# A change to a kernel

A Trainium2 kernel in raw Bass. Each change is traced through the code before it is run; then its result is given, and at the end why.

## The inputs

The reference program's inputs, by name, type and shape:

~~~text
x: float32 [8, 512, 512]
ctx_768: float32 [8, 512, 384]
L0_xattn_Wv: float32 [256, 512]
L0_xattn_bv: float32 [256]
L0_xattn_Wt: float32 [256, 384]
L0_xattn_bt: float32 [256]
L0_ffn_w1: float32 [2048, 512]
L0_ffn_conv_w: float32 [2048, 1, 3]
L0_ffn_conv_b: float32 [2048]
L0_ffn_w2: float32 [512, 2048]
L1_xattn_w_q: float32 [512, 512]
L1_xattn_b_q: float32 [512]
L1_xattn_w_k: float32 [384, 512]
L1_xattn_b_k: float32 [512]
L1_xattn_w_v: float32 [384, 512]
L1_xattn_b_v: float32 [512]
L1_xattn_w_o: float32 [512, 512]
L1_xattn_b_o: float32 [512]
L1_ffn_W_r: float32 [512, 512]
L1_ffn_W_k: float32 [512, 512]
L1_ffn_W_v: float32 [512, 512]
L1_ffn_mu_r: float32 [512]
L1_ffn_mu_k: float32 [512]
~~~

## The kernel

This version passes the check below. Parts that the changes do not touch are left out, as marked.

~~~python
from contextlib import ExitStack
import numpy as np
import concourse.bass as bass
from concourse import mybir
F32 = mybir.dt.float32
F16 = mybir.dt.float16
BF16 = mybir.dt.bfloat16
ALU = mybir.AluOpType
ACT = mybir.ActivationFunctionType
AX = mybir.AxisListType
P = 128
B, S, D = 8, 512, 512
DC, H0, F = 384, 256, 2048
NH, DH = 16, 32
TT = S // P
KD, KC, KH, KF = D // P, DC // P, H0 // P, F // P
# ... lines 17 to 21 left out
MROW = 3 * DH
MS = 64.0
class Tally:
    def __init__(self, sem, per, by=1, credited=None):
        self.sem, self.per, self.by = sem, per, by
# ... lines 27 to 30 left out
    def wait(self, eng, b, k):
        n = self.count(b, k)
        if isinstance(n, int) and n <= 1:
            return
        eng.wait_ge(self.sem, n)
        if not isinstance(n, int) and eng.engine in (mybir.EngineType.Pool, mybir.EngineType.DVE, mybir.EngineType.SP):
            eng.nop(nofuse=True)
def program(nc, x_d, ctx_d, wv_d, bv_d, wt_d, bt_d, w1_d, cw_d, cb_d, w2_d,
            wq_d, bq_d, wk_d, bk_d, wvv_d, bvv_d, wo_d, bo_d, wr_d, wkk_d, wvo_d, mur_d, muk_d, out_d):
    with ExitStack() as ctx:
# ... lines 41 to 44 left out
        banks = [ctx.enter_context(nc.psum_tensor(f"bank{i}", [P, 512], F32)) for i in range(8)]
# ... lines 46 to 49 left out
        env.update(zz=sm("zz", [P, 2 * KD * (S + 1)], F16), cx=sm("cx", [P, 4 * KD * S], F16),
                   wq=sm("wq", [P, 2 * KD * D], F16), wkv=sm("wkv", [P, 4 * KC * D], F16),
                   mu=sm("mu", [P, 2 * KD]), omu=sm("omu", [P, 2 * KD]))
        rows_of = lambda x, lo, hi: x[:, lo * S:hi * S].rearrange("p (c s) -> p c s", s=S)
        zz, cx = env["zz"], env["cx"]
        env.update(rows_of=rows_of, zh=rows_of(zz, 0, KD), zl=rows_of(zz, KD, 2 * KD),
                   cf=cx[:, 0:2 * KC * S].bitcast(F32).rearrange("p (c s) -> p c s", s=S),
                   ch=rows_of(cx, 2 * KC, 3 * KC), cl=rows_of(cx, 3 * KC, 4 * KC),
                   z=env["wkv"][:, 0:2 * TT * D].bitcast(F32).rearrange("p (q d) -> p q d", d=D))
        with ExitStack() as ffn:
# ... lines 60 to 72 left out
            env.update(f_norm=norm_tools(dict(env, tile=f_tile), env["f"], f_sem, f_tally, parts=True))
# ... lines 74 to 83 left out
def norm_tools(env, a, sem, tally, load=None, parts=False):
# ... lines 85 to 123 left out
    if parts:
# ... lines 125 to 145 left out
def cosine_attention(env, x_d, ctx_d, wv_d, bv_d, wt_d, bt_d, raw, w1_d, w2_d, cw_d, cb_d):
    nc, X, tile, banks, ident, ones = (env[k] for k in ("nc", "X", "tile", "banks", "ident", "ones"))
    with ExitStack() as ctx:
        sb = lambda n, shape, dt=F32: ctx.enter_context(nc.sbuf_tensor("a_" + n, shape, dt))
        sem = lambda n: ctx.enter_context(nc.semaphore("a_" + n))
# ... lines 151 to 186 left out
        stats, moments, normalise, ln_p, chunk, ln_t, s_T, s_z, s_rstd = norm_tools(env, a, sem, tally, s_x, parts=True)
# ... lines 188 to 344 left out
        def _(e):
            def low(b, c):
                s_zh.wait(e, b, c + 1)
                e.tensor_tensor(zl[:, c, :], T[c][:, :], zh[:, c, :], ALU.subtract).then_inc(s_zl.sem, 1)
# ... lines 349 to 412 left out
            for c in range(KD):
                low(0, c)
            def step(b, last):
# ... lines 416 to 440 left out
                for c in range(KD):
                    if not last:
                        low(b + 1, c)
# ... lines 444 to 536 left out
def ternary_ffn(env, raw, w2_d, ctx_d, wq_d, wk_d):
    nc, X, banks, ident, ones = (env[k] for k in ("nc", "X", "banks", "ident", "ones"))
    tile = lambda b, q: env["tile"](0 if isinstance(b, int) and b == B else b, q)
    with ExitStack() as ctx:
        sb = lambda n, shape, dt=F32: ctx.enter_context(nc.sbuf_tensor("f_" + n, shape, dt))
        sem = lambda n: ctx.enter_context(nc.semaphore("f_" + n))
# ... lines 543 to 763 left out
        def _(e):
# ... lines 765 to 782 left out
            def low(b, odd, c, bank):
                s_zh.wait(e, b, c + 1)
                e.tensor_tensor(zl(odd, c), bank[:, :], zh(odd, c), ALU.subtract).then_inc(s_zl.sem, 1)
# ... lines 786 to 828 left out
            def step(b, odd, has_a, has_c, ahead, ahead2, extra=False):
                for j in range(KF):
# ... lines 831 to 857 left out
                    if ahead or extra:
                        for c in in_step(lambda c: (11, 11, 12, 12)[c] if c < KD else -1, j):
                            low(b + 1, 1 - odd, c, zbank(c))
# ... lines 861 to 971 left out
def softmax_attention(env, ctx_d, bq_d, bk_d, wv_d, bv_d, wo_d, bo_d, wr_d, wkk_d, mur_d, muk_d):
    nc, X, tile, banks, ident, ones = (env[k] for k in ("nc", "X", "tile", "banks", "ident", "ones"))
    UNITS = 4 * TT
    NSH = 12
# ... lines 976 to 989 left out
    PV_UNIT, DN_LATE = (6, 10, 14), 6
    END_BANK, END_UNITS = (6, 7, 2, 3), (3, 5, 9, 12)
    with ExitStack() as ctx:
        sb = lambda n, shape, dt=F32: ctx.enter_context(nc.sbuf_tensor("s_" + n, shape, dt))
        sem = lambda n: ctx.enter_context(nc.semaphore("s_" + n))
        credited = []
        tally = lambda n, per, by=1: Tally(sem(n), per, by, credited)
        z = sb("z", [P, TT, D])
        a = dict(st=sb("st", [P, TT, 6]), mv=sb("mv", [P, TT, 2]), ve=sb("ve", [P, TT]), rstd=sb("rstd", [P, TT]),
                 z=z)
        zz, cx, wq, wkv, mu, omu = (env[k] for k in ("zz", "cx", "wq", "wkv", "mu", "omu"))
        rows_of, zh, zl, cf, ch, cl = (env[k] for k in ("rows_of", "zh", "zl", "cf", "ch", "cl"))
        qkh, qkl = rows_of(cx, 4 * KC, 4 * KC + 2), rows_of(cx, 4 * KC + 2, 4 * KC + 4)
        part_w = lambda x, k, i: x[:, i * k * D:(i + 1) * k * D]
        wh = dict(q=part_w(wq, KD, 0), k=part_w(wkv, KC, 0), v=part_w(wkv, KC, 2), o=sb("woh", [P, KD * D], F16)[:, :])
        wl = dict(q=part_w(wq, KD, 1), k=part_w(wkv, KC, 1), v=part_w(wkv, KC, 3), o=sb("wol", [P, KD * D], F16)[:, :])
        bq, bk, bv, bo = sb("bq", [P, NG]), sb("bk", [P, NG]), sb("bv", [P, NG]), sb("bo", [P, D])
        qkf = sb("qkf", [P, S])
        QA, KA = sb("QA", [P, NG, 4, S], F16), sb("KA", [P, NG, 4, S], F16)
        V = sb("V", [P, NG, TT, 4 * DH])
        mx, mrow = sb("mx", [P, TT, 4]), sb("mrow", [4, S], F16)
        E = sb("E", [P, 12, S])
        AT = sb("AT", [P, 2, S])
        ath, atl = sb("ath", [P, NG, S], F16), sb("atl", [P, NG, S], F16)
        zf = zz[:, :].bitcast(F32).rearrange("p (c s) -> p c s", s=S + 1)
        xh, xl = rows_of(cx, 0, 2 * KD), rows_of(cx, 2 * KD, 4 * KD)
        flat = lambda x: x.rearrange("p m h s -> p (m h s)").bitcast(F32)
        raw_k, raw_r = flat(QA[:, 0:2, :, :]), flat(QA[:, 2:4, :, :])
        part = [flat(KA[:, 0:1, :, :])[:, k * S:(k + 1) * S] for k in range(2)]
        xf = [flat(KA[:, 1:2, :, :])[:, k * S:(k + 1) * S] for k in range(2)] + [qkf[:, :]]
        mixed_h = [(wq[:, 0:KD * D], wq[:, KD * D:]), (wkv[:, 0:KD * D], wkv[:, KD * D:2 * KD * D])]
        SC, MX, NUM, DEN, R6, R7 = banks[0:2], banks[2:4], banks[4], banks[5], banks[6], banks[7]
        s_hi, s_lo, s_b, s_c = (sem(n) for n in ("hi", "lo", "b", "c"))
        s_raw = [sem(f"raw{i}") for i in range(4)]
        s_cf = tally("cf", 1, 16)
        s_zh, s_zl, s_ch, s_cl = tally("zh", KD), tally("zl", KD), tally("ch", KC), tally("cl", 1)
        s_p, s_qkf, s_qkh, s_qkl = (tally(n, 2 * NG) for n in ("p", "qkf", "qkh", "qkl"))
        s_vp, s_V = tally("vp", NG), tally("V", NG)
        s_sh = [[tally(f"sh{n}{m}", NSH, 16) for n in "qk"] for m in range(NG)]
        s_mx, s_red = tally("mx", 16 * NG), tally("red", 16 * NG)
        s_mT, s_mrow = tally("mT", NG), tally("mrow", NG)
        s_md = [tally(f"md{m}", 1, 16) for m in range(NG)]
        s_sc, s_ex, s_pv = tally("sc", 16 * NG), tally("ex", 16 * NG), tally("pv", 16 * NG)
        s_sum, s_dn, s_av = tally("sum", 4 * NG), tally("dn", 8 * NG), tally("av", NG)
        s_rc, s_an = tally("rc", 4 * NG), tally("an", NG)
        s_ab, s_ah, s_al = (tally(n, NG) for n in ("ab", "ah", "al"))
        s_o, s_res, s_bo = tally("o", TT), tally("res", TT), tally("bo", TT)
        begun = len(credited)
        s_part, s_xf, s_xh, s_xl = (tally(n, 2 * KD) for n in ("part", "xf", "xh", "xl"))
        norm_env = dict(env, tile=lambda b, q: tile(0 if isinstance(b, int) and b == B else b, q))
        stats, moments, normalise, ln_p, chunk, ln_t, s_T, s_z, s_rstd = norm_tools(norm_env, a, sem, tally, parts=True)
        es = E[:, :, :].rearrange("p u s -> p (u s)")
        ws, wa, wvec = load_split([(d.rearrange("(c p) n -> p c n", p=P), st[:, o:o + k * D], wh[n][:, :], wl[n][:, :])
                                   for n, k, d, st, o in (("v", KC, wv_d, es, 0), ("o", KD, wo_d, es, KD * D))],
                                  s_raw, s_hi, s_lo)
        def group(b, m, ahead):
            return (b, m + ahead) if m + ahead < NG else (b + 1, m + ahead - NG)
        def steps(step, e, unrolled=False):
            def batch(b, first, last):
                for m in range(NG):
                    step(b, m, first, last)
            batch(0, True, False)
            if unrolled:
                for b in range(1, B - 1):
                    batch(b, False, False)
            else:
                batches(e, 1, B - 1, lambda b: batch(b, False, False))
            batch(B - 1, False, True)
        def what(b, m, first, last):
            return (None if last and m + 2 >= NG else group(b, m, 2),
                    None if last and m + 1 >= NG else group(b, m, 1),
                    (b, m - 1) if m else None if first else (b - 1, NG - 1))
        def stack(e, b, m, w):
            if w == 0:
                s_sc.wait(e, b, 16 * (m + 1) - 16 * NG)
            s_qkh.wait(e, b, 2 * m + w + 1)
            s_qkl.wait(e, b, 2 * m + w + 1)
            dst = (QA, KA)[w]
            parts = ((qkh, qkh, qkl), (qkh, qkl, qkh))[w]
            for i in range(3):
# ... lines 1070 to 1075 stand in the diff
        def _(e):
            def context(b):
                s_cl.wait(e, b, 0)
                e.dma_start(cf[:, :, :], (ctx_d[bass.ds(b * DC, DC), :]).rearrange("(c p) s -> p c s", p=P))\
                    .then_inc(s_cf.sem, 16)
            def step(b, m, first, last):
                proj = what(b, m, first, last)[0]
                if m == 0 and not last:
                    context(b + 1)
                if proj:
                    stack(e, *proj, 0)
                    stack(e, *proj, 1)
                if last and m == 2:
                    e.wait_ge(s_sc.sem, s_sc.count(b, 16 * 2))
                    e.wait_ge(s_raw[2], 32)
                    e.dma_start(raw_k.rearrange("p (c n) -> p c n", n=D), wkk_d.rearrange("(c p) n -> p c n", p=P))\
                        .then_inc(s_raw[2], 16)
            for dst, src in ((bq, bq_d), (bk, bk_d)):
                e.dma_start(dst[:, :], src).then_inc(s_b, 16)
            ws(e, (0,))
            stack(e, 0, 0, 0)
            for dst, src in ((bv, bv_d), (bo, bo_d)):
                e.dma_start(dst[:, :], src).then_inc(s_raw[3], 16)
            ws(e, (1,))
            stack(e, 0, 1, 0)
            stack(e, 0, 1, 1)
            e.dma_start(mu[:, 0:KD], muk_d).then_inc(s_raw[2], 16)
            e.dma_start(mu[:, KD:2 * KD], mur_d).then_inc(s_raw[2], 16)
            steps(step, e)
            e.wait_ge(s_sc.sem, s_sc.count(B - 1, 16 * NG))
            e.dma_start(raw_r.rearrange("p (c n) -> p c n", n=D), wr_d.rearrange("(c p) n -> p c n", p=P))\
                .then_inc(s_raw[3], 16)
        @block.gpsimd
        def _(e):
            def context(b):
                s_ch.wait(e, b, KC)
                e.tensor_tensor(cl[:, :, :], cf[:, :, :], ch[:, :, :], ALU.subtract).then_inc(s_cl.sem, 1)
            def low(b, m, w):
                s_sh[(m - 1) % NG][w].wait(e, b, NSH if m else 0)
                s_qkh.wait(e, b, 2 * m + w + 1)
                e.tensor_tensor(qkl[:, w, :], qkf[:, :], qkh[:, w, :], ALU.subtract).then_inc(s_qkl.sem, 1)
            def summed(b, m, p, i):
                into, other = (E[:, s + 2 * i:s + 2 * i + 2, :] for s in SLOT[2 * p:2 * p + 2])
                s_pv.wait(e, b, 16 * m + 8 * p + 4)
                s_ex.wait(e, b, 16 * m + 8 * p + 4 + 2 * i + 2)
                e.tensor_tensor(into, into, other, ALU.add).then_inc(s_sum.sem, 1)
            def divided(b, m):
                s_o.wait(e, b, 0)
                s_ah.wait(e, b, m + 1)
                e.tensor_tensor(atl[:, m, :], AT[:, m % 2, :], ath[:, m, :], ALU.subtract).then_inc(s_al.sem, 1)
            def mixed(i):
                s_vp.wait(e, B - 1, NG)
                for w in range(2):
                    s_sh[NG - 1][w].wait(e, B - 1, NSH)
                s_xh.wait(e, 0, i + 1)
                e.tensor_tensor(xl[:, i, :], xf[i % 3], xh[:, i, :], ALU.subtract).then_inc(s_xl.sem, 1)
            def step(b, m, first, last):
                proj, nxt, div = what(b, m, first, last)
                if proj:
                    if m == 2:
                        context(b + 1)
                    low(*proj, 0)
                    low(*proj, 1)
                if last and m == 1:
                    s_p.wait(e, b, 2 * NG - 1)
                    e.memset(zf[:, :, 0:1], 0.0).then_inc(s_c, 1)
                    e.wait_ge(s_raw[2], 32)
                    e.tensor_scalar(omu[:, :], mu[:, :], -1.0, 1.0, ALU.mult, ALU.add).then_inc(s_c, 1)
                summed(b, m, 0, 0)
                summed(b, m, 0, 1)
                if last and m == 3:
                    mixed(0)
                    mixed(1)
                if m == 2:
                    divided(b, 0)
                e.tensor_tensor(tile(b, m), tile(b, m), bo[:, :], ALU.add).then_inc(s_bo.sem, 1)
                if m == 0:
                    ln_p(e, b + 1)
                summed(b, m, 1, 0)
                summed(b, m, 1, 1)
                if div and m != 1:
                    divided(*div)
# ... lines 1158 to 1168 stand in the diff
            mixed(3)
            for q in range(TT):
                e.wait_ge(s_ah.sem, s_ah.count(B - 1, NG) + q)
                cols = slice(q * P, (q + 1) * P)
                e.tensor_tensor(atl[:, NG - 1, cols], AT[:, 1, cols], ath[:, NG - 1, cols], ALU.subtract)\
                    .then_inc(s_al.sem, 1)
        @block.scalar
        def _(e):
            def high(b, c, bank):
                s_p.wait(e, b, -1)
                s_T.wait(e, b, c + 1)
                e.activation(zh[:, c, :], bank[:, :], ACT.Copy).then_inc(s_zh.sem, 1)
            def context(b, c):
                s_cf.wait(e, b, 1)
                s_vp.wait(e, b, 0)
                e.activation(ch[:, c, :], cf[:, c, :], ACT.Copy).then_inc(s_ch.sem, 1)
            def queries(b, m, w):
                s_qkl.wait(e, b, 2 * m + w)
                s_p.wait(e, b, 2 * m + w + 1)
                e.activation(qkf[:, :], (R6, R7)[w][:, :], ACT.Identity, bias=(bq, bk)[w][:, m:m + 1],
                             scale=1 / WS).then_inc(s_qkf.sem, 1)
                s_sh[(m - 1) % NG][w].wait(e, b, NSH if m else 0)
                s_qkf.wait(e, b, 2 * m + w + 1)
                e.activation(qkh[:, w, :], qkf[:, :], ACT.Copy).then_inc(s_qkh.sem, 1)
            def values(b, m, bank=None):
                s_pv.wait(e, b, 16 * (m + 1) - 16 * NG)
                s_vp.wait(e, b, m + 1)
                e.activation(V[:, m, :, :], (bank or (R6, R7)[m == 3])[:, :].rearrange("p (t d) -> p t d", t=TT), ACT.Copy, scale=1 / WS)\
                    .then_inc(s_V.sem, 1)
            def exponential(b, m, u):
                k, h = divmod(u, 4)
                if k == 0:
                    s_dn.wait(e, b, 8 * m - 4)
                if k == 1:
                    s_sum.wait(e, b, 4 * m - 1 + h // 2)
                    s_pv.wait(e, b, 16 * m)
                if k == 2:
                    s_dn.wait(e, b, 8 * m)
                if k == 3:
                    s_sum.wait(e, b, 4 * m + 1 + h // 2)
                    s_pv.wait(e, b, 16 * m + 8)
                e.wait_ge(s_sc.sem, s_sc.count(b, 16 * m + u + 1))
                e.activation(E[:, SLOT[k] + h, :], SC[u % 2][:, :], ACT.Exp, scale=1.0 / float(np.sqrt(DH)))\
                    .then_inc(s_ex.sem, 1)
            def numerators(b, m):
                s_al.wait(e, b, m - 1)
                e.wait_ge(s_pv.sem, s_pv.count(b, 16 * (m + 1)))
                e.activation(AT[:, m % 2, :], NUM[:, :], ACT.Copy).then_inc(s_av.sem, 1)
            def divided(b, m):
                e.wait_ge(s_an.sem, s_an.count(b, m + 1))
                e.activation(AT[:, m % 2, :], AT[:, m % 2, :], ACT.Identity, bias=bv[:, m:m + 1]).then_inc(s_ab.sem, 1)
                s_o.wait(e, b, 0)
                s_ab.wait(e, b, m + 1)
                e.activation(ath[:, m, :], AT[:, m % 2, :], ACT.Copy).then_inc(s_ah.sem, 1)
            def rows(b, m):
                s_mT.wait(e, b, m + 1)
                s_md[(m - 1) % NG].wait(e, b, 1 if m else 0)
                e.activation(mrow[:, :], MX[0][0:4, :], ACT.Copy, scale=-1.0 / MS).then_inc(s_mrow.sem, 1)
                e.wait_ge(s_mrow.sem, s_mrow.count(b, m + 1))
                s_sc.wait(e, b, 16 * (m + 1) - 16 * NG)
                e.dma_start(QA[MROW:MROW + 1, m, :, :], mrow[0:4, :]).then_inc(s_md[m].sem, 16)
            def shifted(c):
                s_p.wait(e, B - 1, 2 * NG - 1)
                s_T.wait(e, B, c + 1)
                e.activation(zf[:, c, 1:S + 1], R7[:, :], ACT.Copy).then_inc(s_zh.sem, 1)
            def mix(i):
                if i < KD:
                    c = i
                    if i == 0:
                        e.wait_ge(s_sc.sem, s_sc.count(B - 1, 16 * 2))
                        e.wait_ge(s_c, 3)
                        s_vp.wait(e, B - 1, NG)
                    s_zh.wait(e, B, c + 1)
                    s_xf.wait(e, 0, max(i - 1, 0))
                    e.activation(part[i % 2], zf[:, c, 0:S], ACT.Copy, scale=omu[:, i:i + 1]).then_inc(s_part.sem, 1)
                if i:
                    s_xf.wait(e, 0, i)
                    e.activation(xh[:, i - 1, :], xf[(i - 1) % 3], ACT.Copy).then_inc(s_xh.sem, 1)
            def step(b, m, first, last):
                proj, nxt, div = what(b, m, first, last)
                if m == 2 and not last:
                    for c in range(KC):
                        context(b + 1, c)
                if proj:
                    queries(*proj, 0)
                if div and N_UNIT[m] < 0:
                    numerators(*div)
                for u in range(UNITS):
                    if u == UNITS - 1 and nxt:
                        rows(*nxt)
                    if m == 1 and u - 1 in T_UNITS:
                        if last:
                            shifted(T_UNITS.index(u - 1))
                        else:
                            high(b + 1, T_UNITS.index(u - 1), R7)
                    exponential(b, m, u)
                    if last and m == 3 and u in MIX_UNITS:
                        mix(MIX_UNITS.index(u))
                    if div and u == N_UNIT[m]:
                        numerators(*div)
                    if proj and u == K_UNITS[m][-1] + 1:
                        queries(*proj, 1)
                    if proj and u == min(V_UNITS[m][-1] + 1, UNITS - 1):
                        values(*proj)
                    if m == 2 and u == A_LATE:
                        divided(b, 0)
                    if div and m != 1 and u == A_UNIT:
                        divided(*div)
            e.wait_ge(s_b, 32)
# ... lines 1278 to 1288 stand in the diff
            e.wait_ge(s_lo, 2)
            e.wait_ge(s_raw[3], 32)
            steps(step, e, unrolled=True)
            numerators(B - 1, NG - 1)
            e.wait_ge(s_raw[3], 48)
            s_p.wait(e, B - 1, 2 * NG)
            s_vp.wait(e, B - 1, NG)
            e.activation(mixed_h[1][0], raw_r, ACT.Copy, scale=WS).then_inc(s_hi, 1)
            s_o.wait(e, B - 1, 0)
            for q in range(TT):
                cols = slice(q * P, (q + 1) * P)
                e.wait_ge(s_an.sem, s_an.count(B - 1, NG) + q)
                e.activation(AT[:, 1, cols], AT[:, 1, cols], ACT.Identity, bias=bv[:, NG - 1:NG]).then_inc(s_ab.sem, 1)
                e.wait_ge(s_ab.sem, s_ab.count(B - 1, NG) + q)
                e.activation(ath[:, NG - 1, cols], AT[:, 1, cols], ACT.Copy).then_inc(s_ah.sem, 1)
        @block.vector
        def _(e):
            def low(b, c, bank):
                s_zh.wait(e, b, c + 1)
                e.tensor_tensor(zl[:, c, :], bank[:, :], zh[:, c, :], ALU.subtract)\
                    .then_inc(s_zl.sem, 1)
            def maximum(b, m, k):
                h, q = divmod(k, TT)
                s_mT.wait(e, b, m)
                s_mx.wait(e, b, 16 * m + k + 1)
                e.tensor_reduce(mx[:, q, h:h + 1], MX[q % 2][:, :], AX.X, ALU.max).then_inc(s_red.sem, 1)
            def reciprocals(b, m, i):
                s_dn.wait(e, b, 8 * (m + 1))
                e.reciprocal(DEN[:, i * P:(i + 1) * P], DEN[:, i * P:(i + 1) * P]).then_inc(s_rc.sem, 1)
            def divide(b, m):
                s_av.wait(e, b, m + 1)
                s_rc.wait(e, b, 4 * (m + 1))
                e.tensor_tensor(AT[:, m % 2, :], AT[:, m % 2, :], DEN[:, :], ALU.mult).then_inc(s_an.sem, 1)
            def residual(b, q, bank=R6):
                s_bo.wait(e, b, q + 1)
                s_o.wait(e, b, q + 1)
                e.scalar_tensor_tensor(tile(b, q), bank[:, :], 1 / WS, tile(b, q), ALU.mult, ALU.add)\
                    .then_inc(s_res.sem, 1)
            def mix(i):
                s_part.wait(e, 0, i + 1)
                s_xl.wait(e, 0, max(i - 2, 0))
                if i == 2:
                    s_qkl.wait(e, B - 1, 2 * NG)
                e.scalar_tensor_tensor(xf[i % 3], zf[:, i % KD, 1:S + 1], mu[:, i:i + 1], part[i % 2],
                                       ALU.mult, ALU.add).then_inc(s_xf.sem, 1)
            def step(b, m, first, last):
                proj, nxt, div = what(b, m, first, last)
                if last and m == 0:
                    s_res.wait(e, 1, 0)
                if m == 2 and not first:
                    residual(b - 1, TT - 1)
                if nxt:
                    for k in range(MAX_AHEAD):
                        maximum(*nxt, k)
                for u in range(UNITS):
                    if m == 1 and not first and u in RESIDUAL:
                        residual(b - 1, RESIDUAL[u])
                    if m == 1 and not last and u - 1 in T_UNITS:
                        low(b + 1, T_UNITS.index(u - 1), R7)
                    if last and m == 3:
                        if u == 1:
                            e.wait_ge(s_raw[2], 48)
                            s_p.wait(e, b, 2 * NG - 1)
                            e.tensor_scalar(mixed_h[0][0], raw_k, WS, None, ALU.mult).then_inc(s_lo, 1)
                            e.wait_ge(s_lo, 3)
                            e.scalar_tensor_tensor(mixed_h[0][1], raw_k, WS, mixed_h[0][0], ALU.mult, ALU.subtract)\
                                .then_inc(s_lo, 1)
                        if u in XF_UNITS:
                            mix(XF_UNITS.index(u))
                    if nxt and u + MAX_AHEAD < UNITS:
                        maximum(*nxt, u + MAX_AHEAD)
                    if div:
                        for i in RC_UNITS[m].get(u, ()):
                            reciprocals(*div, i)
                    if div and u == AN_UNIT:
                        divide(*div)
                    if m == 0:
                        if u in STATS_UNITS:
                            stats(e, b + 1, STATS_UNITS.index(u))
                        if u == STATS_UNITS[-1]:
# ... lines 1369 to 1375 stand in the diff
            steps(step, e, unrolled=True)
            s_av.wait(e, B - 1, NG)
            for i in range(TT):
                cols = slice(i * P, (i + 1) * P)
                reciprocals(B - 1, NG - 1, i)
                e.wait_ge(s_rc.sem, s_rc.count(B - 1, 4 * (NG - 1) + i + 1))
                e.tensor_tensor(AT[:, 1, cols], AT[:, 1, cols], DEN[:, cols], ALU.mult).then_inc(s_an.sem, 1)
            e.wait_ge(s_hi, 3)
            s_p.wait(e, B - 1, 2 * NG)
            e.scalar_tensor_tensor(mixed_h[1][1], raw_r, WS, mixed_h[1][0], ALU.mult, ALU.subtract)\
                .then_inc(s_lo, 1)
            for q in range(TT):
                residual(B - 1, q, banks[END_BANK[q]])
        @block.tensor
        def _(e):
            reader = {}
            def take(i):
                t, b, k = reader[i]
                t.wait(e, b, k)
            def product(bank, wide_h, wide_l, tall_h, tall_l, c, n):
                e.matmul(bank, wide_h(c), tall_h(c), start=(c == 0), stop=False)
                e.matmul(bank, wide_h(c), tall_l(c), start=False, stop=False)
                return e.matmul(bank, wide_l(c), tall_h(c), start=False, stop=(c == n - 1))
            def queries(b, m, w, c):
                n, k, xh, xl = (("q", KD, zh, zl), ("k", KC, ch, cl))[w]
                if c == 0:
                    if m == 0:
                        (s_zl, s_cl)[w].wait(e, b, (KD, 1)[w])
                    if 6 + w in reader:
                        take(6 + w)
                    reader[6 + w] = (s_qkf, b, 2 * m + w + 1)
                cols = lambda x: lambda c: x[n][:, c * D + m * P:c * D + (m + 1) * P]
                last = product((R6, R7)[w][:, :], cols(wh), cols(wl), lambda c: xh[:, c, :], lambda c: xl[:, c, :], c, k)
                if c == k - 1:
                    last.then_inc(s_p.sem, 1)
            def values(b, m, t, i=None):
                begin = i is not None
                i = i if begin else 6 + (m == 3)
                if t == 0 and not begin:
                    take(i)
                    reader[i] = (s_V, b, m + 1)
                rows = lambda x: lambda c: x[:, c, t * P:(t + 1) * P]
                cols = lambda x: lambda c: x["v"][:, c * D + m * P:c * D + (m + 1) * P]
                for c in range(KC):
                    last = product(banks[i][:, t * P:(t + 1) * P], rows(ch), rows(cl), cols(wh), cols(wl), c, KC)
                if t == TT - 1:
                    last.then_inc(s_vp.sem, 1)
            def maximum(b, m, k):
                h, q = divmod(k, TT)
                if k == 0:
                    e.wait_ge(s_sh[m][0].sem, s_sh[m][0].count(b, NSH))
                    e.wait_ge(s_sh[m][1].sem, s_sh[m][1].count(b, NSH))
                    s_mrow.wait(e, b, m)
                s_red.wait(e, b, 16 * m + k - 1)
                e.matmul(MX[k % 2][:, :], QA[0:MROW, m, h, q * P:(q + 1) * P], KA[0:MROW, m, h, :],
                         start=True, stop=True).then_inc(s_mx.sem, 1)
            def rows(b, m):
                e.wait_ge(s_red.sem, s_red.count(b, 16 * (m + 1)))
                for q in range(TT):
                    last = e.transpose(MX[0][0:4, q * P:(q + 1) * P], mx[:, q, :], ident[:, :])
                last.then_inc(s_mT.sem, 1)
            def score(b, m, u):
                t, h = divmod(u, 4)
                if u == 0:
                    e.wait_ge(s_md[m].sem, s_md[m].count(b, 1))
                s_ex.wait(e, b, 16 * m + u - 1)
                e.matmul(SC[u % 2][:, :], KA[0:MROW + 1, m, h, t * P:(t + 1) * P], QA[0:MROW + 1, m, h, :],
                         start=True, stop=True).then_inc(s_sc.sem, 1)
            def attend(b, m, t):
                if t == 0:
                    s_av.wait(e, b, m)
                e.wait_ge(s_ex.sem, s_ex.count(b, 16 * m + 4 * t + 4))
                for h in range(4):
                    e.matmul(NUM[h * DH:(h + 1) * DH, :], V[:, m, t, h * DH:(h + 1) * DH], E[:, SLOT[t] + h, :],
                             start=(t == 0), stop=(t == TT - 1)).then_inc(s_pv.sem, 1)
            def denominators(b, m, p):
                if p == 0:
                    s_an.wait(e, b, m)
                e.wait_ge(s_sum.sem, s_sum.count(b, 4 * m + 2 * p + 2))
                for h in range(4):
                    e.matmul(DEN[h * DH:(h + 1) * DH, :], ones[:, 0:DH], E[:, SLOT[2 * p] + h, :], start=(p == 0), stop=(p == 1))\
                        .then_inc(s_dn.sem, 1)
            def transposed(b, c, end=False):
                if c == 0:
                    s_z.wait(e, b, TT)
                take(7)
                chunk(e, b, c, R7)
                reader[7] = (s_zh if end else s_zl, b, c + 1)
            def output(b, q, c, i=6, end=False):
                if end:
                    e.wait_ge(s_al.sem, s_al.count(b, c + 1) + (q if c == NG - 1 else 0))
                elif c == 0 and q == 0:
                    s_al.wait(e, b, NG)
                if c == 0:
                    if i == 2:
                        s_mrow.wait(e, b, NG)
                    elif i == 3:
                        e.wait_ge(s_red.sem, s_red.count(b, 16 * NG))
                    else:
                        take(i)
                    reader[i] = (s_res, b, q + 1)
                rows = lambda x: lambda c: x[:, c, q * P:(q + 1) * P]
                cols = lambda x: lambda c: x["o"][:, c * D:(c + 1) * D]
                last = product(banks[i][:, :], rows(ath), rows(atl), cols(wh), cols(wl), c, NG)
                if c == NG - 1:
                    last.then_inc(s_o.sem, 1)
            def step(b, m, first, last):
                proj, nxt, div = what(b, m, first, last)
                if m == 0:
                    reader[6], reader[7] = (s_V, b, 2), (s_qkf, b, 4)
                if m == 2 and nxt:
                    for k in range(MAX_AHEAD):
                        maximum(*nxt, k)
                if proj:
                    for c in range(KD):
                        queries(*proj, 0, c)
                if proj and -1 in K_UNITS[m]:
                    queries(*proj, 1, 0)
                if m in (1, 3) and nxt:
                    for k in range(MAX_AHEAD):
                        maximum(*nxt, k)
                if div:
                    attend(*div, TT - 1)
                    denominators(*div, 0)
                if m == 0 and nxt:
                    for k in range(MAX_AHEAD):
                        maximum(*nxt, k)
                for u in range(UNITS):
                    if u == UNITS - 1 and nxt:
                        rows(*nxt)
                    score(b, m, u)
                    if nxt and u + MAX_AHEAD < UNITS:
                        maximum(*nxt, u + MAX_AHEAD)
                    if m == 1 and u in T_UNITS:
                        transposed(b + 1, T_UNITS.index(u), last)
                    if proj and u in K_UNITS[m]:
                        queries(*proj, 1, K_UNITS[m].index(u))
                    if m == 1 and not first:
                        for q, c in OUTPUT.get(u, ()):
                            output(b - 1, q, c)
                    if proj and u in V_UNITS[m]:
                        values(*proj, V_UNITS[m].index(u))
                    if div and u == DN_LATE:
                        denominators(*div, 1)
                    if u in PV_UNIT:
                        attend(b, m, PV_UNIT.index(u))
                    if last and m == NG - 1 and u in END_UNITS:
                        q = END_UNITS.index(u)
                        for c in range(2):
                            output(b, q, c, END_BANK[q], True)
            for m in range(2):
                for w, k in ((0, KD), (1, KC)):
# ... lines 1528 to 1538 stand in the diff
            steps(step, e)
            attend(B - 1, NG - 1, TT - 1)
            denominators(B - 1, NG - 1, 0)
            denominators(B - 1, NG - 1, 1)
            for c in range(2, NG):
                for q in range(TT):
                    output(B - 1, q, c, END_BANK[q], True)
def channel_mix(env, wvo_d, out_d):
    nc, X, tile, banks, ident = (env[k] for k in ("nc", "X", "tile", "banks", "ident"))
    with ExitStack() as ctx:
        sb = lambda n, shape, dt=F32: ctx.enter_context(nc.sbuf_tensor("m_" + n, shape, dt))
        sem = lambda n: ctx.enter_context(nc.semaphore("m_" + n))
        credited = []
        tally = lambda n, per, by=1: Tally(sem(n), per, by, credited)
        a = dict(st=sb("st", [P, TT, 6]), mv=sb("mv", [P, TT, 2]), ve=sb("ve", [P, TT]), rstd=sb("rstd", [P, TT]),
                 z=sb("z", [P, TT, D]))
        zz, cx, wq, wkv, mu, omu = (env[k] for k in ("zz", "cx", "wq", "wkv", "mu", "omu"))
        stage = sb("stage", [P, KD * D])
        zf = zz[:, :].bitcast(F32).rearrange("p (c s) -> p c s", s=S + 1)
        part, xf = sb("part", [P, 2, S]), sb("xf", [P, 3, S])
        xh, xl = (cx[:, k * 2 * KD * S:(k + 1) * 2 * KD * S].rearrange("p (c s) -> p c s", s=S) for k in range(2))
        kf, kk = sb("kf", [P, 2, S]), sb("kk", [P, 3, S])
        kh, kl = sb("kh", [P, KD, S], F16), sb("kl", [P, KD, S], F16)
        r, y = sb("r", [P, TT, D]), sb("y", [P, 2, D])
        wh = [wq[:, 0:KD * D], wkv[:, 0:KD * D], sb("wvh", [P, KD * D], F16)[:, :]]
        wl = [wq[:, KD * D:], wkv[:, KD * D:2 * KD * D], sb("wvl", [P, KD * D], F16)[:, :]]
        T, KB, RB, VB = banks[0:2], banks[2:4], banks[4:6], banks[6:8]
        s_hi, s_lo = sem("hi"), sem("lo")
        s_raw = [sem("raw")]
        s_zf = tally("zf", KD)
        s_part, s_xf, s_xh, s_xl = (tally(n, 2 * KD) for n in ("part", "xf", "xh", "xl"))
        s_kp, s_kf, s_kk, s_kh, s_kl = (tally(n, KD) for n in ("kp", "kf", "kk", "kh", "kl"))
        s_rp, s_r, s_vp, s_y, s_x = (tally(n, TT) for n in ("rp", "r", "vp", "y", "x"))
        s_out = tally("out", 1, 16)
        others = len(credited)
        ln_v, ln_p, ln_t, s_T, s_z = norm_tools(env, a, sem, tally)
        ws, wa, wvec = load_split([(wvo_d.rearrange("(c p) n -> p c n", p=P), stage[:, :], wh[2], wl[2])], s_raw, s_hi, s_lo)
        credit(nc, credited, [s_zf, *credited[others:]], [s_part, s_xf, s_xh, s_xl])
        block = ctx.enter_context(nc.Block())
        @block.sync
        def _(e):
            ws(e)
            def store(b):
                s_x.wait(e, b, TT)
                s_out.wait(e, b, 0)
                e.dma_start(out_d[bass.ds(b, 1), :, :].rearrange("o (q p) d -> p (o q) d", p=P),
                            X[:, bass.ds(b * (TT * D), TT * D)].rearrange("p (q d) -> p q d", d=D))\
                    .then_inc(s_out.sem, 16)
            store(0)
            batches(e, 1, B, store)
            s_out.wait(e, B, 0)
        @block.gpsimd
        def _(e):
            def mixed(b, first=0):
                for i in range(first, 2 * KD):
                    s_xh.wait(e, b, i + 1)
                    e.tensor_tensor(xl[:, i, :], xf[:, i % 3, :], xh[:, i, :], ALU.subtract).then_inc(s_xl.sem, 1)
            def squared(b):
                s_vp.wait(e, b, 0)
                for m in range(KD):
                    s_kh.wait(e, b, m + 1)
                    e.tensor_tensor(kl[:, m, :], kk[:, m % 3, :], kh[:, m, :], ALU.subtract).then_inc(s_kl.sem, 1)
            def step(b, last):
                if not last:
                    ln_p(e, b + 1)
                squared(b)
                if not last:
                    mixed(b + 1)
            mixed(0, KD)
            step(0, False)
            batches(e, 1, B - 1, lambda b: step(b, False))
            step(B - 1, True)
        @block.scalar
        def _(e):
            def transposed(b):
                s_xf.wait(e, b, 0)
                for c in range(KD):
                    s_T.wait(e, b, c + 1)
                    e.activation(zf[:, c, 1:S + 1], T[c % 2][:, :], ACT.Copy).then_inc(s_zf.sem, 1)
            def mix(b, i, begun=0):
# ... lines 1619 to 1699 left out
        def _(e):
# ... lines 1701 to 1722 left out
            def values(b):
                for q in range(TT):
                    if q == 0:
                        s_kl.wait(e, b, KD)
                    s_y.wait(e, b, max(q - 1, 0))
                    rows = lambda x: lambda c: x[:, c, q * P:(q + 1) * P]
                    product(VB[q % 2][:, :], rows(kh), rows(kl), lambda c: wh[2][:, c * D:(c + 1) * D],
                            lambda c: wl[2][:, c * D:(c + 1) * D], KD).then_inc(s_vp.sem, 1)
            def step(b, last, first=False):
# ... lines 1732 to 1737 left out
                values(b)
# ... lines 1739 to 1775 left out
~~~

## The check

Each version is built for the chip and then run in the instruction-level simulator with its race detector on. The run must end, and the outputs must be finite and agree with the reference within bounds. A version can fail by a data race, a semaphore race, a deadlock, NaN or inf, wrong values, a read of memory that it has not written, or a refusal by the build. The simulator fills memory that was never written with NaN and refuses most reads of bytes that still belong to an earlier tile.

## Change 1, to the kernel above

~~~diff
--- before.py
+++ after.py
@@ -1070,6 +1070,15 @@
                 for h in range(4):
                     e.dma_start(dst[i * DH:(i + 1) * DH, m, h, :], parts[i][h * DH:(h + 1) * DH, w, :])\
                         .then_inc(s_sh[m][w].sem, 16)
+        def copied(e, w):
+            s_qkh.wait(e, 0, w + 1)
+            s_qkl.wait(e, 0, w + 1)
+            dst = (QA, KA)[w]
+            parts = ((qkh, qkh, qkl), (qkh, qkl, qkh))[w]
+            for i in range(3):
+                for h in range(4):
+                    e.tensor_copy(dst[i * DH:(i + 1) * DH, 0, h, :], parts[i][h * DH:(h + 1) * DH, w, :])\
+                        .then_inc(s_sh[0][w].sem, 16)
         credit(nc, credited, [s_zh, s_zl, s_cf, s_ch, *credited[begun + 4:]])
         block = ctx.enter_context(nc.Block())
         @block.sync
@@ -1158,11 +1167,10 @@
             context(0)
             low(0, 0, 0)
             low(0, 0, 1)
-            s_qkl.wait(e, 0, 2)
+            low(0, 1, 0)
+            low(0, 1, 1)
             e.memset(KA[MROW:MROW + 1, :, :, :], MS).then_inc(s_c, 1)
             e.wait_ge(s_c, 1)
-            low(0, 1, 0)
-            low(0, 1, 1)
             e.wait_ge(s_raw[3], 32)
             steps(step, e)
             mixed(2)
@@ -1278,11 +1286,10 @@
             queries(0, 0, 0)
             queries(0, 0, 1)
             wa(e, (0,))
-            stack(e, 0, 0, 1)
-            for m in range(2):
-                values(0, m, SC[m])
+            values(0, 0, SC[0])
             queries(0, 1, 0)
             queries(0, 1, 1)
+            values(0, 1, SC[1])
             wa(e, (1,))
             e.wait_ge(s_c, 1)
             rows(0, 0)
@@ -1369,7 +1376,9 @@
                             moments(e, b + 1)
                     if m == 1 and u < TT:
                         normalise(e, b + 1, (u,))
+            copied(e, 0)
             wvec(e, (0,))
+            copied(e, 1)
             for k in range(UNITS):
                 maximum(0, 0, k)
             wvec(e, (1,))
@@ -1528,11 +1537,12 @@
                     for c in range(k):
                         queries(0, m, w, c)
             e.wait_ge(s_lo, 1)
-            for m in range(2):
-                for t in range(TT):
-                    values(0, m, t, m)
+            for t in range(TT):
+                values(0, 0, t, 0)
             for k in range(UNITS):
                 maximum(0, 0, k)
+                if k % TT == 1:
+                    values(0, 1, k // TT, 1)
             rows(0, 0)
             s_V.wait(e, 0, 2)
             e.wait_ge(s_lo, 2)
~~~

### Trace

1. Hunks in order.
   - Hunk 1 (1070) adds `copied(e, w)`: 12 copies from `qkh`/`qkl` into `QA` or `KA` group 0, each adding 16 to `s_sh[0][w]`.
   - Hunk 2 (1158, gpsimd) drops `s_qkl.wait(e, 0, 2)` and moves `low(0, 1, 0)`, `low(0, 1, 1)` ahead of the memset of `KA` row 96 and its `s_c` increment.
   - Hunk 3 (1278, scalar) drops `stack(e, 0, 0, 1)` and puts `values(0, 1, SC[1])` after the two `queries(0, 1, w)`.
   - Hunk 4 (1369, vector) puts `copied(e, 0)` before `wvec(e, (0,))` and `copied(e, 1)` after it.
   - Hunk 5 (1528, tensor) spreads the four products of `values(0, 1, t, 1)` (bank 1) over the `maximum` loop (banks 2 and 3).

2. Operands of the copies. For i=0, h=0, w=0 the source is `qkh[0:32, 0, :]` and the destination `QA[0:32, 0, 0, :]`. For i=2, h=3 the source is `qkl[96:128, 0, :]` and the destination `QA[64:96, 0, 3, :]`. Each is 32 partitions by 512 F16, SBUF to SBUF, with every start at a multiple of 32. Source and destination quadrants differ, but there is one tensor input only, so the Trainium skill's VectorE hang condition (two SBUF tensor inputs in different quadrants) cannot apply. The dtype is unchanged, so the values equal those a DMA would move.

3. The amount. `s_sh` is `tally(..., NSH, 16)`, so one stacking is 12 × 16 = 192. Twelve copies at 16 add 192. The Trainium skill gives compute increments as by 1, while another line says "can"; a larger step on a copy keeps the arithmetic intact. Nothing printed refuses it.

4. Does each new copy replace an old transfer? For w=1 the old writer was `stack(e, 0, 0, 1)` on scalar. Hunk 3 removes it, and `copied(e, 1)` takes its place, so `KA[0:96, 0]` has one writer in batch 0. For w=0 the old writer is in the sync block, right after `ws(e, (0,))`: `stack(e, 0, 0, 0)`. No hunk covers those lines: hunk 1 ends at old line 1075, before the block's body, and hunk 2 begins at 1158. The offsets agree: +9 after hunk 1, and hunk 2 starts at +9 (1158 to 1167). The sync transfer therefore remains.

5. Follow w=0, m=0, b=0 on both queues. Sync executes `s_sc.wait(e, 0, 16 - 64)`, which asks for nothing yet, then `s_qkh` and `s_qkl` at count 1, then 12 DMAs into `QA[i*32:(i+1)*32, 0, h, :]`. Vector executes `s_qkh.wait(e, 0, 1)` and `s_qkl.wait(e, 0, 1)`, then 12 copies into the same `QA[i*32:(i+1)*32, 0, h, :]`. Both are released by the same `low(0, 0, 0)` increment.
   Could another wait order them? Vector does not wait on `s_sh[0][0]` before `copied(e, 0)`, and sync does not wait on it inside `stack`. `ws(e, (0,))` precedes the transfer on sync, but vector's `wvec(e, (0,))` comes after `copied(e, 0)`, so even a wait on `s_raw` there would not help, and such a wait would concern the weight loads anyway. Two unordered writers touch the same bytes of `QA`. The bytes are equal, yet nothing orders the accesses: a write-write conflict on every schedule.

6. The semaphore in the same place. `s_sh[0][0]` now receives 192 from the DMAs and 192 from the copies. `low(0, 1, 0)` on gpsimd and `queries(0, 1, 0)` on scalar wait for the first 192. Any mix of 16s can meet that, for example six copies and six DMAs. `queries(0, 1, 0)` may then rewrite `qkh[:, 0, :]` while remaining DMAs still read it, and `maximum(0, 0, 0)` on tensor may read `QA` group 0 while DMAs still write it. In batch 1 the total is already a full round ahead, so the wait `s_sh[0][0].count(1, NSH)` is met before that batch's stack lands. This semaphore fault and these further data faults follow from the same surviving line, but those waits come after the first pair of conflicting writes.

7. Hunk 2: does the memset need the dropped wait? `KA[96:97, ...]` is partition 96; the copies and stacks end at row 95, so no overlap arises. `low(0, 1, 1)` waits for `s_sh[0][1]`, which `copied(e, 1)` supplies, and for `s_qkh` at 4, which scalar's `queries(0, 1, 1)` supplies before scalar reaches `e.wait_ge(s_c, 1)`. The later `s_c` position closes no cycle.

8. Hunks 3 and 4 as a chain. Scalar's `values(0, 0, SC[0])` needs `s_vp` 1; tensor gives it after `e.wait_ge(s_lo, 1)`, which `wvec(e, (0,))` on vector is needed for (its body is left out). Vector reaches it after `copied(e, 0)`, which needs only `low(0, 0, 0)`. Tensor's `queries(0, 1, w)` take banks 6 and 7 after `s_qkf` counts 1 and 2, issued earlier on scalar. `copied(e, 1)` needs `low(0, 0, 1)`. No cycle appears.

9. Hunk 5. k = 1, 5, 9, 13 give t = 0, 1, 2, 3, all into bank 1, each in its own 128 columns; no group is left open when the next starts. `maximum` uses banks 2 and 3. Scalar reads bank 1 after `s_vp` 2, raised at t=3. Tensor waits `s_V.wait(e, 0, 2)` before it goes on to the scores, so bank 1 is not overwritten early. `maximum` needs `s_red` from vector, whose loop precedes `wvec(e, (1,))`; scalar's `wa(e, (1,))` comes after `values(0, 1, SC[1])` and is not needed by that loop. This hunk closes.

10. Weighing. The copy into `KA`, the bank 1 interleaving and the moved memset all hold. What does not hold is `QA` group 0 in batch 0: the sync queue's `stack(e, 0, 0, 0)` and vector's `copied(e, 0)` both write it, released by one event and ordered by nothing. The doubled `s_sh[0][0]` is a semaphore race from the same cause, with its first wait on the far side of the conflicting writes, so it ranks second. The forecast is a data race on `QA`, with the semaphore race as the nearest alternative.

Verdict before the run: it fails with a data race (chance of passing: 4 in 100).

### Result

The version failed with a data race.

~~~text
RaceCondition: Single-core race (core 0)
WRITE(s_QA) without proper synchronization with prior op WRITE(s_QA) that updates s_shq0 to 17, but this WRITE only waited on s_shq0 >= 0. The prior op is SDMA packets on HWDGE queue of SP (qSPDynamicHW) engines 0,1,2,3,4,5,6,7,8,9,10,11,12,13,14,15 (#28 on engine 0).
Prior Instruction I-7565 :  SP DMACopy wait:S[s_qkl]>=2 out=[dt.float16@s_QA_set:[[8192, 32], [1, 512]]] in=[dt.float16@sm_cx_set+6144:[[8192, 32], [1, 512]]] queue=qSPDynamicHW mode=Copy oob_is_err=True cce_op=AluOpType.bypass single_packet=False ant_dge_precooked=False  update:S[s_shq0]+=16
Current Instruction I-11390 : DVE TensorCopy out=[dt.float16@s_QA_set:[[8192, 32], [1, 512]]] in=[dt.float16@sm_cx_set+6144:[[8192, 32], [1, 512]]]  update:S[s_shq0]+=16
~~~

## Trying a fix

Step 5 found this fault: the prior write, I-7565, is the surviving `stack(e, 0, 0, 0)` on SP, whose first transfer lifts `s_shq0` from 1 to 17; the current write, I-11390, is the first copy of `copied(e, 0)`. Only the SP line must go.

~~~diff
--- before.py
+++ after.py
@@ -1103,5 +1103,4 @@
                 e.dma_start(dst[:, :], src).then_inc(s_b, 16)
             ws(e, (0,))
-            stack(e, 0, 0, 0)
             for dst, src in ((bv, bv_d), (bo, bo_d)):
                 e.dma_start(dst[:, :], src).then_inc(s_raw[3], 16)
~~~

`copied(e, 0)` becomes the only batch 0 writer of `QA[0:96, 0]`, and its 12 increments of 16 give exactly the 192 that `low(0, 1, 0)`, `queries(0, 1, 0)` and `maximum(0, 0, 0)` wait for. The SP transfers of batch 1 follow through `s_sc` and `s_qkh`. Remaining risks are a semaphore raised first by DVE and later by DMAs, and the left-out weight loading; the printed order shows no cycle. Chance of passing: 88 in 100.

The patched version failed with a data race.

~~~text
RaceCondition: Serialization hazard (Pool instruction with Q7 core 6 writing SBUF partitions 96-111 then Pool instruction with Q7 core 0 writing SBUF partitions 96-111): the earlier instruction is Pool instruction #396 and engine Pool is only synchronized with Pool instructions through #395 when the current instruction issues; two Q7 cores both reading, or both writing, the same 16 SBUF partitions at the same time can corrupt data and hang the Pool engine (seen on trn2 hardware). Make the Pool engine wait for the earlier instruction's completion before it issues the current one.
Earlier instruction:
I-7976 :  PL TensorTensor wait:S[s_qkh]>=5 out=[dt.float16@sm_cx_set+7680:[[8192, 128], [1, 512]]] in=[dt.float32@s_qkf_set:[[512, 128], [1, 512]], dt.float16@sm_cx_set+6656:[[8192, 128], [1, 512]]] op=AluOpType.subtract  update:S[s_qkl]++1
Current instruction:
[cut]
~~~

### A second try, on top of the first

The first cause was right: the conflict on `QA` is gone, and a fault of hunk 2 that it hid now shows. The earlier instruction, I-7976, waits for `s_qkh` at 5, one credit plus four, and writes `qkl[:, 1, :]` at offset 7680: it is `low(0, 1, 1)`. Counted from partition 0, core 6 serves partitions 96-111. The current instruction is cut; in code order it is the memset of `KA` from partition `MROW` = 96, where core 0 serves them. Pool is synchronized only through #395. The dropped `s_qkl.wait(e, 0, 2)` had covered both earlier calls; with four calls ahead, the count must be 4. Step 7 looked only for overlapping bytes and missed this. Waiting just before the memset keeps the new order; the existing wait on `s_c` covers what follows.

~~~diff
--- before.py
+++ after.py
@@ -1169,4 +1169,5 @@
             low(0, 1, 0)
             low(0, 1, 1)
+            s_qkl.wait(e, 0, 4)
             e.memset(KA[MROW:MROW + 1, :, :, :], MS).then_inc(s_c, 1)
             e.wait_ge(s_c, 1)
~~~

The fourth `s_qkl` increment marks completion of `low(0, 1, 1)`, so core 6 is done before core 0 starts on partitions 96-111. Apart from the one starting credit, only Pool raises `s_qkl`, and all four increments precede the wait in program order, so it closes no cycle. The memset still writes only row 96. The remaining risk is another hidden fault, perhaps around `s_shq0`, raised first by copies and later by transfers, or in left-out loading code. Chance of passing: 88 in 100.

The patched version passed the check.

The run confirms both lines together: without SP's `stack(e, 0, 0, 0)`, and with `s_qkl.wait(e, 0, 4)` before the memset, the check passes; the patched version was not run on a chip. The patch cures both faults and gives up only the memset's overlap with `low(0, 1, 1)`. The memset and its `s_c` wait could instead follow `s_qkl.wait(e, 0, 2)`, as before the change. "Step 7 looked only for overlapping bytes" is false: it also checked for a cycle.

## Why change 1 failed

The rule, that a write must be synchronized with a prior write of the same bytes from another engine, is the first message's. Before the change rows 0 to 95 of each group 0 slice had one writer in batch 0: sync for w=0, scalar for w=1.

The second rule: Pool instructions need a completion wait or an explicit drain between them when different Q7 cores could both read, or both write, the same 16 partitions at the same time. The Trainium skill's GPSIMD page says that consecutive Pool instructions are no barrier between the cores.

The two writes to `QA` carry equal bytes, but a chip would likely be harmed (not run). The twelve copies alone can lift `s_sh[0][0]` to 193 while DMAs still run, so `queries(0, 1, 0)` may rewrite `qkh` under them, and they can store group 1 data in group 0. With batch 0's copies and transfers the count is 385, exactly batch 1's requirement, so the `s_sh[0][0]` wait of `maximum(1, 0, 0)` is met before that batch's stack into `QA`; its `s_sh[0][1]` wait still holds it until `KA` is stacked.

The trace in hindsight. The trace's forecast was right. Steps 4 and 5 decided it.

Step 7, where it finds no need for the dropped wait, and step 10, where it says that the moved memset holds, were wrong: disjoint bytes and the absence of a cycle do not settle the order of two Pool instructions.

Step 2's "cannot apply" is too wide: one input bars a copy from being the first instruction of the hang, but a copy in a 2-port mode has a `read2` and can be the second; no first one is printed. Its "Source and destination quadrants differ" holds for nine of the twelve copies; where i equals h, as in its first example, they are the same.

Step 6's semaphore fault recounts correctly (385 with the starting 1) and is absent from the patched version. The first run stopped before it.

Step 8 rests partly on the left-out body of `wvec`. The first message shows DVE with `+=16`, so step 3's increment reached the simulator.

To carry over. When a transfer is moved from one queue to another, find every old call that fills the same slice for the same round and check that each is gone or ordered with the new one; a surviving one doubles the writes, and the count too where it raises the same semaphore. When a wait between Pool instructions is dropped, compare their start partitions as well as their bytes.
